# A change to a kernel

A Trainium2 kernel in raw Bass. Each change is traced through the code before it is run; then its result is given, and at the end why.

## The inputs

From the reference program:

~~~python
kernel_name = 'mk_adaln_d1_jaxref_r8_40161d'
_drawn_inputs = setup_inputs
def setup_inputs(seed: int=0):
    np.random.seed(seed)
    _w = jnp.asarray
    def _L0_attn_setup():
        import jax, jax.numpy as jnp
        import numpy as np
        B, L, E, H = (4, 128, 128, 16)
        D = E // H
        SPARSITY = 0.4
        NEG_INF = jnp.float32(-1e+30)
        key = jax.random.key(seed)
        ks = jax.random.split(key, 8)
        s = 0.02
        return {'hidden_states': jax.random.normal(ks[0], (B, L, E), jnp.float32), 'qkv_w': jax.random.normal(ks[1], (3 * E, E), jnp.float32) * s, 'qkv_b': jax.random.normal(ks[2], (3 * E,), jnp.float32) * s, 'r_w1': jax.random.normal(ks[3], (E // 4, E), jnp.float32) * s, 'r_b1': jax.random.normal(ks[4], (E // 4,), jnp.float32) * s, 'r_w2': jax.random.normal(ks[5], (H, E // 4), jnp.float32) * s, 'r_b2': jax.random.normal(ks[6], (H,), jnp.float32) * s}
    _L0_attn_in = _L0_attn_setup()
    def _L0_ffn_setup():
        import jax, jax.numpy as jnp
        import numpy as np
        B, T, D, E = (4, 128, 128, 8)
        HD = 4 * D
        key = jax.random.key(seed)
        k1, k2, k3, k4 = jax.random.split(key, 4)
        std = 0.5 * D ** (-0.5)
        bound = 3.0 ** 0.5 * std
        x = jax.random.normal(k1, (B, T, D), dtype=jnp.float32)
        router_w = jax.random.normal(k2, (E, D), dtype=jnp.float32) * 0.02
        expert_fc = jax.random.uniform(k3, (E, D, HD), dtype=jnp.float32, minval=-bound, maxval=bound)
        expert_proj = jax.random.normal(k4, (E, D, HD), dtype=jnp.float32) * 0.02
        return {'x': x, 'router_w': router_w, 'expert_fc': expert_fc, 'expert_proj': expert_proj}
    _L0_ffn_in = _L0_ffn_setup()
    _L0_c = _w((lambda *s: np.random.randn(*s).astype(np.float32) * 0.05)(1, 128))
    _L0_wmod = _w((lambda *s: np.random.randn(*s).astype(np.float32) * 0.05)(128, 6 * 128) * 128 ** (-0.5))
    _d = {'L0_attn_hidden_states': _L0_attn_in['hidden_states'], 'L0_attn_qkv_w': _L0_attn_in['qkv_w'], 'L0_attn_qkv_b': _L0_attn_in['qkv_b'], 'L0_attn_r_w1': _L0_attn_in['r_w1'], 'L0_attn_r_b1': _L0_attn_in['r_b1'], 'L0_attn_r_w2': _L0_attn_in['r_w2'], 'L0_attn_r_b2': _L0_attn_in['r_b2'], 'L0_ffn_router_w': _L0_ffn_in['router_w'], 'L0_ffn_expert_fc': _L0_ffn_in['expert_fc'], 'L0_ffn_expert_proj': _L0_ffn_in['expert_proj'], 'L0_c': _L0_c, 'L0_wmod': _L0_wmod}
    _x0 = _d['L0_attn_hidden_states']
    _d['L0_attn_hidden_states'] = jax.random.normal(jax.random.fold_in(jax.random.key(seed), 1), (1, 2048, 128), dtype=_x0.dtype)
    del _x0
    return _d
def setup_inputs(seed=0):
    import zlib
    import numpy as np
    out = dict(_drawn_inputs(seed))
    spreads = {}
    factors = {'L0_attn_qkv_w': 8.0,
     'L0_attn_qkv_b': 8.0,
     'L0_attn_r_w1': 8.0,
     'L0_attn_r_b1': 8.0,
     'L0_attn_r_w2': 8.0}
    for name, (base, spread) in spreads.items():
        noise = np.random.default_rng([zlib.crc32(name.encode()), seed]).standard_normal(out[name].shape)
        drawn = base * np.exp(spread * noise) if base else spread * noise
        out[name] = jnp.asarray(drawn.astype(out[name].dtype))
    for name, factor in factors.items():
        out[name] = (out[name] * factor).astype(out[name].dtype)
    return out
~~~

## The kernel

This version passes the check below. Parts that the changes do not touch are left out, as marked.

~~~python
import itertools
from contextlib import ExitStack
import concourse.bass as bass
from concourse import mybir
P = 128
F32 = mybir.dt.float32
BF16 = mybir.dt.bfloat16
FP16 = mybir.dt.float16
I32 = mybir.dt.int32
U32 = mybir.dt.uint32
ALU = mybir.AluOpType
ACT = mybir.ActivationFunctionType
AX = mybir.AxisListType
L = 2048
E = 128
H = 16
D = E // H
KEEP = int(L * 0.4)
NT = L // P
NP = H // 2
RH = E // 4
# ... lines 22 to 24 left out
BLOCKS = 7
SHARED = 3
STEPS = 13
EVEN_ORDER = [0, 1, 2, 4, 5, 6, 3]
ODD_ORDER = [3, 0, 1, 2, 4, 5, 6]
# ... lines 30 to 32 left out
KROWS = 6 * D
SROWS = KROWS + PARTS
SUNITS = 64
TURNED = [4, 5, 6, 0, 1, 2]
STEP_COLUMN = [TURNED.index(x) for x in EVEN_ORDER[:6]] + [6] + [7 + TURNED.index(x) for x in ODD_ORDER[1:]]
SCORE_COLS = [[(3 * P, 6 * P + REM), (0, 3 * P)], [(10 * P, 13 * P), (6 * P + GAP, 10 * P)]]
LEAD = 46
UNITS = list(range(SUNITS))
# ... lines 41 to 46 stand in the diff
assert len(UNITS) % RING == 0
ROUNDS = 11
CHUNKS = 8
CT = L // CHUNKS
def constants():
# ... lines 52 to 55 left out
    cols["same_head"] = (p[:, None] % H == p[None, :] % H)
    cols["before"] = (p[:, None] % H == p[None, :] % H) & (p[:, None] // H < p[None, :] // H)
# ... lines 58 to 61 left out
    add = np.zeros((P, NP, STEPS))
# ... lines 63 to 67 left out
    lo = np.where(p % H % 2 == 0, SHARED * P + REM, SHARED * P)
# ... lines 69 to 78 left out
    cols["steps"] = np.broadcast_to(st.reshape(1, -1), (P, 4 * (ROUNDS + 1)))
    at, n = {}, 0
    for k, v in cols.items():
        at[k] = (n, n + v.shape[1])
        n += v.shape[1]
    table = np.concatenate([np.asarray(v, np.float32) for v in cols.values()], axis=1)
    return np.ascontiguousarray(table), at
def has(i, step):
    return not isinstance(i, int) or 0 <= i + step < NP
def product(engine, factor, i):
    return factor * i if isinstance(i, int) else engine.snap(factor * i)
def build(nc, x, w_q, w_kv, b_q, b_kv, w_r1, b_r1, w_r2, b_r2, c_col, wmod, w_route, w_fc, w_proj, const, out):
    _, at = constants()
    NCONST = const.shape[1]
    q_parts_dram = nc.dram_tensor("q_parts_dram", (H, PARTS, D, L), BF16, kind="Internal").ap()
    kv_dram = nc.dram_tensor("kv_dram", (L * H, 2 * D), F32, kind="Internal").ap()
    slots_dram = nc.dram_tensor("slots_dram", (SLOT_TILES * P, E + 1), F32, kind="Internal").ap()
    with ExitStack() as ctx:
# ... lines 97 to 100 left out
        def sem(name):
            return ctx.enter_context(nc.semaphore(name))
# ... lines 103 to 105 left out
        WKV = sb("WKV", [P, 2 * E])
# ... lines 107 to 109 left out
        WMOD = sb("WMOD", [P, 6 * E])
# ... lines 111 to 128 left out
        HT = sb("HT", [P, SLOT_TILES * P])
        H1 = sb("H1", [P, 512])
        R0 = sb("R0", [P, CT])
        R = sb("R", [P, CT])
# ... lines 133 to 159 left out
        idx = sb("idx", [P, 2, STEPS], I32)
        G = sb("G", [P, 2, STEPS, 2 * D])
        KR = sb("KR", [P, 2, 2, STEPS, D])
        KS = sb("KS", [P, 2, STEPS, 64], BF16)
        RS = sb("RS", [P, 2, P], BF16)
        VS = sb("VS", [P, 2, STEPS, 32])
        KTM = sb("KTM", [P, 2, STEPS * P], BF16)
        KTE = sb("KTE", [P, 2, STEPS * P], BF16)
        QSM = sb("QSM", [P, 2, L], BF16)
        QSE = sb("QSE", [P, 2, L], BF16)
        identb = sb("identb", [P, P], BF16)
# ... lines 171 to 187 left out
        WROUTE = sb("WROUTE", [P, NE])
# ... lines 189 to 207 left out
        B0 = work[:, 0:7, :].rearrange("p n c -> p (n c)").rearrange("p (h t b) -> p h t b", h=H, t=NT)
# ... lines 209 to 211 left out
        WB = QSM[:, :, :].bitcast(F32)
        RELU = QSE[:, :, :].bitcast(F32)
        RL, R2 = RELU[:, 0, :].rearrange("p (a c) -> p a c", a=2), RELU[:, 1, :].rearrange("p (a c) -> p a c", a=2)
        WFC, WPROJ = WB[:, :, 0:HD], WB[:, :, HD:]
        HS = KV[:, :, :].rearrange("p t c -> p (t c)")[:, 0:SLOT_TILES * (E + 1)].rearrange("p (t e) -> p t e", e=E + 1)
        H2T = AT[:, :, :].rearrange("p t e -> p (t e)")
        YS = PR[:, :, :].rearrange("p a c -> p (a c)")[:, 0:SLOT_TILES * P].rearrange("p (t e) -> p t e", e=E)
        ST = ps("ST", [P, 2, 1024])
        SC = ps("SC", [P, RING, 512])
        OP = ps("OP", [P, 512])
        MP, MI = SC[:, 1, :], SC[:, 2, :]
        def bank(pos):
            return SC[:, pos % RING, :]
        def bank16(pos):
            return SC[:, pos % RING, :].bitcast(BF16)
# ... lines 227 to 229 left out
        ident, same_head, before = cc("ident"), cc("same_head"), cc("before")
        token, blocks, row_add, steps = cc("token"), cc("blocks"), cc("row_add"), cc("steps")
# ... lines 232 to 264 left out
        sel_pe = sem("sel_pe")
        pos_done = sem("pos_done")
        pos_ready = sem("pos_ready")
        onehot_ready = sem("onehot_ready")
# ... lines 269 to 275 stand in the diff
        bp_ready = sem("bp_ready")
        onehot_odd = sem("onehot_odd")
        apart_ready = sem("apart_ready")
        paced = sem("paced")
        turning = sem("turning")
        k_step = sem("k_step")
        v_step = sem("v_step")
# ... lines 283 to 288 stand in the diff
        qsm_even = sem("qsm_even")
        qsm_odd = sem("qsm_odd")
        qse_even = sem("qse_even")
# ... lines 292 to 341 left out
        tile_ready = sem("tile_ready")
        block = ctx.enter_context(nc.Block())
        x_t = x[0].rearrange("(t p) e -> p t e", p=P)
# ... lines 345 to 351 stand in the diff
                sp.dma_start(X[:, 4 * g:4 * g + 4, :], x_t[:, 4 * g:4 * g + 4, :]).then_inc(x_in[g], 16)
                if g == 1:
                    sp.dma_start(C[:, :], const).then_inc(const_in, 16)
# ... lines 355 to 366 left out
            def load_q(dst, i, par, loaded):
                for e in range(2):
                    src = q_parts_dram[bass.ds(2 * i + e, 1), :, :, :].rearrange("h a d l -> (h a d) l")
                    for row, n in ((0, 3), (3, 2), (5, 1)):
                        sp.dma_start(dst[64 * e + D * row:64 * e + D * (row + n), par, :],
                                     src[0:D * n, :]).then_inc(loaded, 16)
# ... lines 373 to 376 left out
            def feed(i, b):
                if has(i, 1):
                    if has(i, -1):
                        sp.wait_ge(st_filled, 2 * STEPS * i)
                    load_q(QSE, i + 1, 1 - b, [qse_even, qse_odd][1 - b])
                m_rows(i, b, 1)
                if has(i, 2):
                    sp.wait_ge(s_filled, SUNITS * (i + 1))
                    load_q(QSM, i + 2, b, [qsm_even, qsm_odd][b])
                if has(i, 1):
                    m_rows(i + 1, 1 - b, 0)
            load_q(QSM, 0, 0, qsm_even)
            load_q(QSE, 0, 0, qse_even)
            load_q(QSM, 1, 1, qsm_odd)
# ... lines 391 to 397 left out
            for n, w_part in enumerate((w_fc, w_proj)):
# ... lines 399 to 407 left out
        def _(pool):
# ... lines 409 to 412 left out
            nc.gpsimd.memset(KS[:, :, :, :], 0.0).then_inc(pool_step, 1)
# ... lines 414 to 416 left out
            nc.gpsimd.memset(RS[:, :, :], 0.0).then_inc(init_pool, 1)
            nc.gpsimd.memset(G[:, :, :, :], 0.0).then_inc(init_pool, 1)
            pool.wait_ge(wr2_zero, 3)
            pool.wait_ge(w_in, 16 * 9)
            for j in range(4):
                for u in range(2):
                    c0 = 32 * j + H * u
                    nc.gpsimd.tensor_copy(WR2[32 * j:32 * j + RH, u, c0:c0 + H], WR2S[32 * j:32 * j + RH, :])\
                        .then_inc(wr2_in, 1)
                    pool.wait_ge(wr2_in, 2 * j + u + 1)
            nc.gpsimd.memset(KTM[:, :, :], 0.0).then_inc(init_pool, 1)
            nc.gpsimd.memset(QSM[:, :, :], 0.0).then_inc(init_pool, 1)
# ... lines 429 to 431 left out
            for b in range(2):
                nc.gpsimd.memset(KS[:, b, :, KROWS:SROWS], 1.0).then_inc(pool_step, 1)
                pool.wait_ge(pool_step, next_step())
                nc.gpsimd.tensor_copy(KS[:, b, 6, KROWS:SROWS], holds.to_broadcast([P, PARTS])).then_inc(pool_step, 1)
                pool.wait_ge(pool_step, next_step())
                nc.gpsimd.memset(VS[:, b, 0:6, D:D + 1], 1.0).then_inc(pool_step, 1)
                pool.wait_ge(pool_step, next_step())
                nc.gpsimd.memset(VS[:, b, 7:13, 16 + D:16 + D + 1], 1.0).then_inc(pool_step, 1)
                pool.wait_ge(pool_step, next_step())
                nc.gpsimd.tensor_copy(VS[0:64, b, 6, D:D + 1], holds[0:64, :]).then_inc(pool_step, 1)
                pool.wait_ge(pool_step, next_step())
                nc.gpsimd.tensor_copy(VS[64:128, b, 6, 16 + D:16 + D + 1], holds[64:128, :]).then_inc(pool_step, 1)
                pool.wait_ge(pool_step, next_step())
            pool.wait_ge(w_in, 16 * 9)
            def add_bias(n):
                pool.wait_ge(kv_ready, n + 1)
                kv2 = KV[:, 2 * n:2 * n + 2, :]
                nc.gpsimd.tensor_tensor(kv2, kv2, BKV[:, :].rearrange("p (a c) -> p a c", a=1).to_broadcast([P, 2, 2 * E]),
                                        ALU.add).then_inc(kv_biased, 1)
            pool.wait_ge(q_ready, 8)
            nc.gpsimd.tensor_tensor(QR[:, 0, :], QF[:, :], QP[:, 0, :], ALU.subtract).then_inc(qpart_p, 1)
# ... lines 453 to 455 left out
            nc.gpsimd.tensor_tensor(QR[:, 1, :], QR[:, 0, :], QP[:, 1, :], ALU.subtract).then_inc(qpart_p, 1)
# ... lines 457 to 460 left out
            def onehot(i, b):
                pool.wait_ge(idx_mm, i - 1)
                pool.wait_ge(prep_ready, i)
# ... lines 464 to 514 stand in the diff
                    pool.wait_ge(pv_done, STEPS * (i - 1))
                    pool.sem_inc(paced, 1)
                nc.gpsimd.tensor_copy(VS[:, b, 0:6, 0:D], G[:, b, 0:6, D:2 * D]).then_inc(v_step, 1)
                pool.wait_ge(v_step, 3 * i + 1)
                pool.sem_inc(paced, 1)
                nc.gpsimd.tensor_copy(VS[:, b, 7:13, 16:16 + D], G[:, b, 7:13, D:2 * D]).then_inc(v_step, 1)
                pool.wait_ge(v_step, 3 * i + 2)
                pool.sem_inc(paced, 1)
                nc.gpsimd.tensor_copy(VS[0:64, b, 6, 0:D], G[0:64, b, 6, D:2 * D]).then_inc(v_step, 1)
                pool.wait_ge(v_step, 3 * i + 3)
# ... lines 525 to 536 stand in the diff
                prep(i, b)
                if has(i, 1):
                    onehot(i + 1, 1 - b)
                prep_v(i, b)
# ... lines 541 to 547 left out
            for g in range(4):
                nc.gpsimd.tensor_tensor(GAT[:, 4 * g:4 * g + 4, :], AT[:, 4 * g:4 * g + 4, :],
                                        gate[:, 0:1, :].to_broadcast([P, 4, E]), ALU.mult).then_inc(gated, 1)
            pool.wait_ge(slot_ready, 1)
            pool.wait_ge(slots_zero, 16)
            for t in range(NT):
                pool.indirect_dma_start(
                    slots_dram, bass.IndirectOffsetOnAxis(ap=slot[:, t:t + 1].bitcast(U32), axis=0), XN2[:, t, :], None,
                    bounds_check=SLOT_TILES * P - 1, oob_is_err=False).then_inc(scattered, 16)
            pool.wait_ge(owner_ready, 1)
            pool.wait_ge(out_in, 16)
            for n in range(SLOT_TILES):
                pool.wait_ge(y_ready, n + 1)
                pool.indirect_dma_start(
                    out[0], bass.IndirectOffsetOnAxis(ap=owner[:, n:n + 1].bitcast(U32), axis=0), YS[:, n, :], None,
                    bounds_check=L - 1, oob_is_err=False, compute_op=ALU.add).then_inc(added, 16)
        @block.scalar
        def _(act):
# ... lines 566 to 575 left out
            act.dma_start(slots_dram.rearrange("(t p) e -> p t e", p=P),
                          zeros[:, :].rearrange("p (a e) -> p a e", a=1).to_broadcast([P, SLOT_TILES, E + 1]))\
# ... lines 578 to 600 left out
            for n in range(NT // 2):
                act.wait_ge(kv_done, n + 1)
                nc.scalar.activation(KV[:, 2 * n:2 * n + 2, :].rearrange("p t c -> p (t c)"),
                                     [OP[:, :], MI][n % 2], ACT.Copy).then_inc(kv_ready, 1)
                if n == 2:
                    act.wait_ge(qpart_p, 1)
                    nc.scalar.activation(QP[:, 1, :], QR[:, 0, :], ACT.Copy).then_inc(qpart_a, 1)
            act.wait_ge(qpart_p, 2)
# ... lines 609 to 615 stand in the diff
                if has(i, -1):
                    act.wait_ge(otr_done, i)
                nc.scalar.activation(OS[:, :], OP[:, :], ACT.Copy).then_inc(o_copied, 1)
            KT_STEP = UNITS.index("turn_k") * STEPS // len(UNITS)
            def take_columns(i, b):
                act.wait_ge(onehot_odd, i)
                act.wait_ge(idx_mm, i - 1)
                nc.scalar.activation(rA[:, :], rF[:, :, bass.ds(2 * i + 1, 1)].rearrange("p t a -> p (t a)"), ACT.Copy)\
                    .then_inc(rA_ready, 1)
                nc.scalar.activation(BP[:, b, :, :], B1[:, bass.ds(2 * i, 2), :, :].rearrange("p e t c -> p e (t c)"),
                                     ACT.Copy).then_inc(bp_ready, 1)
                act.wait_ge(rA_ready, i - 1)
            def distances(i, b, t):
                places = rA[:, t:t + 1] if has(i, -2) else rF[:, t, 2 * i + 1:2 * i + 2]
                nc.scalar.activation(apart[:, t, :], place16[:, :], ACT.Abs, scale=-1.0, bias=places)\
                    .then_inc(apart_ready, 1)
            def onehot_of_distances(i, b):
                act.wait_ge(apart_ready, NT * (i + 1))
                if has(i, -2):
                    act.wait_ge(idx_mm, i - 1)
# ... lines 636 to 643 left out
                onehot_of_distances(i, i)
            act.wait_ge(onehot_ready, 4)
            take_columns(2, 0)
            for t in range(NT):
# ... lines 648 to 654 stand in the diff
                    for half in range(2):
                        act.wait_ge(st_filled, halves_before + 2 * s + half + 1)
                        if has(i, -1) or s >= 2:
                            act.wait_ge(pv_done, steps_before + s - 1)
                        nc.scalar.activation(PR[:, (b + s) % 2, 1024 * half:1024 * half + 1024], ST[:, half, :], ACT.Exp,
# ... lines 660 to 665 stand in the diff
                        if s == 0:
                            take_columns(i + 3, 1 - b)
                        if 1 <= s <= NT // 2:
                            distances(i + 3, 1 - b, 2 * s - 2)
# ... lines 670 to 699 left out
            def squared_relu(n, b):
                act.wait_ge(up_done, n + 1)
                if not isinstance(n, int) or n >= 2:
# ... lines 703 to 712 left out
        def _(dve):
# ... lines 714 to 745 left out
            v.tensor_copy(mod_col[:, :], OP[:, 0:6]).then_inc(mod_ready, 1)
# ... lines 747 to 773 left out
            v.tensor_copy(identb[:, :], ident).then_inc(init_dve, 1)
# ... lines 775 to 777 left out
            v.tensor_scalar(cand[:, 0, :], steps[:, 0:4], 0.5, None, ALU.add).then_inc(dve_step, 1)
            dve.wait_ge(dve_step, next_step())
            for r in range(ROUNDS):
# ... lines 781 to 783 left out
                if r + 1 <= ROUNDS:
                    v.tensor_scalar(etab[:, r, :], steps[:, 4 * (r + 1):4 * (r + 2)], cand[:, r, 0:1], None,
# ... lines 786 to 791 left out
                v.scalar_tensor_tensor(cand[:, r + 1, :], nge[:, r:r + 1].to_broadcast([P, 4]),
# ... lines 793 to 800 left out
            v.tensor_tensor_scan(SG[:, :], ones[:, 0:1].to_broadcast([P, CT]), GT[:, :], 0.0, ALU.mult, ALU.add)\
                .then_inc(dve_step, 1)
            dve.wait_ge(dve_step, next_step())
            v.tensor_tensor_scan(SE[:, :], ones[:, 0:1].to_broadcast([P, CT]), EQ[:, :], 0.0, ALU.mult, ALU.add)\
# ... lines 805 to 811 left out
            v.tensor_tensor(need[:, 1:2], need[:, 0:1], offs[:, 1:2], ALU.subtract).then_inc(dve_step, 1)
# ... lines 813 to 836 left out
            dve.wait_ge(dve_step, next_step())
            v.tensor_copy(rF[:, :, :].rearrange("p t h -> p (t h)"), rI[:, :]).then_inc(pos_ready, 1)
            v.tensor_copy(aF[:, :, :].rearrange("p t h -> p (t h)"), aI[:, :]).then_inc(pos_ready, 1)
# ... lines 840 to 846 stand in the diff
            def maximum(b, u, pos, units_before):
                e, half = u // 32, u % 2
                a, z = SCORE_COLS[e][half]
                dve.wait_ge(s_filled, units_before + u + 1)
                v.tensor_reduce(MXU[:, b, u:u + 1], bank(pos)[:, 0:z - a], AX.X, ALU.max)\
                    .then_inc(s_reduced, 1)
            def split_max(i, b, e):
                k = 5 * (2 * i + e)
                dve.wait_ge(s_reduced, SUNITS * i + 32 * (e + 1))
# ... lines 856 to 858 left out
                if has(i, -1):
                    dve.wait_ge([mtr_even, mtr_odd][e], i)
                for part in range(PARTS - 1):
                    v.tensor_copy(SM[:, e, part, :], NM[:, part, 0:NT]).then_inc(m_chain, 1)
                    dve.wait_ge(m_chain, k + 2 * part + 2)
                    v.tensor_tensor(NM[:, part + 1, 0:NT], NM[:, part, 0:NT], SM[:, e, part, :], ALU.subtract)\
# ... lines 865 to 867 left out
            def copy_mt(i, e, pos):
                dve.wait_ge([mtr_even, mtr_odd][e], i + 1)
                if has(i, -1):
# ... lines 871 to 877 stand in the diff
                dve.wait_ge(kt_even, i + 1)
                if has(i, -2):
                    dve.wait_ge(st_filled, 2 * STEPS * (i - 1))
                v.tensor_copy(KTE[:, b, :], KTM[:, b, :]).then_inc(kte_ready, 1)
            def normalize(i, pos):
                dve.wait_ge(otr_done, i + 1)
                t = bank(pos).rearrange("p (b g c) -> p b g c", b=4, g=4)
                if has(i, -1):
                    dve.wait_ge(o_norm, 2 * i)
                v.reciprocal(REC[:, :, :, :], t[:, :, :, D::16]).then_inc(rec_ready, 1)
                dve.wait_ge(rec_ready, i + 1)
                for e in range(2):
                    dst = AT[:, :, bass.ds(2 * D * i + D * e, D)].rearrange("p (g b) d -> p b g d", g=4)
                    v.tensor_tensor(dst, t[:, :, :, 16 * e:16 * e + D],
                                    REC[:, :, :, e:e + 1].to_broadcast([P, 4, 4, D]), ALU.mult)\
                        .then_inc(o_norm, 1)
            def onehot(i, b):
                for t in range(NT):
                    last = v.tensor_scalar(A1[:, b, 0, t, :], place16[:, :], rF[:, t, 2 * i:2 * i + 1], None,
                                           ALU.is_equal)
                last.then_inc(onehot_ready, 1)
            def columns(h0, h1):
                for h in range(h0, h1):
                    e = h % 2
                    v.tensor_tensor(B0[:, h, :, :], aF[:, :, h:h + 1].to_broadcast([P, NT, BLOCKS]),
                                    blocks[:, BLOCKS * e:BLOCKS * (e + 1)].rearrange("p (a n) -> p a n", a=1)
                                    .to_broadcast([P, NT, BLOCKS]), ALU.is_equal).then_inc(b_parts, 1)
                dve.wait_ge(b_parts, h1)
                last = v.tensor_tensor(B1[:, h0:h1, :, :], B0[:, h0:h1, :, :],
                                       token.rearrange("p (a t b) -> p a t b", a=1, b=1)
                                       .to_broadcast([P, h1 - h0, NT, BLOCKS]), ALU.mult)
                last.then_inc(onehot_ready, 1)
            dve.wait_ge(pos_ready, 3)
            columns(0, 2)
            onehot(0, 0)
            index(0, 0, 0)
# ... lines 914 to 936 stand in the diff
                    elif kind == "turn_m_odd":
                        copy_mt(i, 1, pos)
                        if not last_pair:
                            copy_kte(i + 1, 1 - b)
                    elif kind == "turn_m_even":
                        if not last_pair:
                            copy_mt(i + 1, 0, pos)
                    elif kind == "turn_k":
                        if has(i, 2):
                            copy_kt(i + 2, b, pos)
                    else:
                        u = LEAD + kind
                        if u < SUNITS:
                            maximum(b, u, pos, units)
                            if u == SUNITS - 1:
                                split_max(i, b, 1)
                        elif not last_pair:
                            maximum(1 - b, u - SUNITS, pos, units + SUNITS)
                            if u - SUNITS == 31:
# ... lines 956 to 962 left out
            normalize(NP - 1, 0)
# ... lines 964 to 974 left out
            def normalize2(g):
# ... lines 976 to 978 left out
                for t in range(4 * g, 4 * g + 4):
                    v.tensor_scalar(XN2[:, t, 0:E], X2[:, t, :], mv[:, t, 0:1], rstd[:, t:t + 1], ALU.subtract,
# ... lines 981 to 991 left out
            def bc(ap):
                return ap.rearrange("p (t a) -> p t a", a=1).to_broadcast([P, NT, NE])
            LG = OP[:, 0:NT * NE]
            v.tensor_reduce(LM[:, 0, :], te(LG), AX.X, ALU.max).then_inc(tail_dve, 1)
            dve.wait_ge(tail_dve, 1)
            v.tensor_tensor(te(LE[:, 0, :]), te(LG), bc(LM[:, 0, :]), ALU.subtract).then_inc(tail_dve, 1)
# ... lines 998 to 1019 left out
            v.tensor_copy(TOT[:, :, :].rearrange("p e t -> p (e t)"), OP[:, P:2 * P]).then_inc(tail_step, 1)
# ... lines 1021 to 1026 left out
            v.tensor_tensor(EN[:, 0, :], ends, starts, ALU.subtract).then_inc(tail_step, 1)
# ... lines 1028 to 1039 left out
            v.tensor_tensor(TE[:, :, :], cc("slot_tile").rearrange("p (s e) -> p s e", e=NE),
                            EN[:, 3:4, :].to_broadcast([P, SLOT_TILES, NE]), ALU.is_ge).then_inc(tail_step, 1)
# ... lines 1042 to 1045 left out
            v.tensor_tensor(EN[:, 4, :], EN[:, 3, :], EN[:, 2, :], ALU.subtract).then_inc(tail_step, 1)
# ... lines 1047 to 1100 left out
        def _(pe):
            mm = nc.tensor.matmul
            pe.wait_ge(const_in, 16)
            pe.wait_ge(silu_ready, 2)
            for c in range(6):
                last = mm(OP[:, c:c + 1], WMOD[:, P * c:P * c + P], silu[:, :], start=True, stop=True)
            for a, c in ((0, 2), (1, 5)):
                last = mm(OP[:, P + P * a:2 * P + P * a], silu_b[:, :], WMOD[:, P * c:P * c + P], start=True, stop=True)
            last.then_inc(mod_done, 1)
            for g in range(4):
                for t in range(4 * g, 4 * g + 4):
                    pe.wait_ge(xn_ready, t + 1)
                    last = nc.tensor.transpose(ST[:, g // 2, 512 * (g % 2) + P * (t % 4):512 * (g % 2) + P * (t % 4) + P],
                                               XN[:, t, :], ident)
                last.then_inc(xt_done, 1)
            pe.wait_ge(w_in, 16 * 9)
            for j in range(4):
                pe.wait_ge(ht_ready, j + 1)
                last = mm(SC[32 * j:32 * j + RH, 0, :], WR1[:, :], HT[:, 512 * j:512 * j + 512], start=True, stop=True)
            last.then_inc(h1_done, 1)
            pe.wait_ge(wr2_in, 8)
            pe.wait_ge(h1_ready, 1)
            mm(SC[:, 1, 0:CT], WR2[:, 0, :], H1[:, 0:CT], start=True, stop=False)
            mm(SC[:, 1, 0:CT], WR2[:, 1, :], H1[:, CT:2 * CT], start=False, stop=True).then_inc(logit_done, 1)
            pe.wait_ge(gate_ready, 1)
            def q_chunk(g):
                mm(ST[:, g // 2, 512 * (g % 2):512 * (g % 2) + 512], WQ[:, :], HT[:, 512 * g:512 * g + 512],
                   start=True, stop=True).then_inc(q_done, 1)
            def kv(n):
                if n >= 2:
                    pe.wait_ge(kv_ready, n - 1)
                to = [OP[:, :], MI][n % 2]
                for t in range(2):
                    last = mm(to[:, 2 * E * t:2 * E * t + 2 * E], HT[:, P * (2 * n + t):P * (2 * n + t) + P], WKV[:, :],
                              start=True, stop=True)
                last.then_inc(kv_done, 1)
            pe.wait_ge(score0, 2)
            for r in range(ROUNDS):
                pe.wait_ge(search_dve, 3 * (r + 1))
                mm(SC[:, r % 2, 0:3], same_head, cnt[:, r, :], start=True, stop=True).then_inc(search_pe, 1)
# ... lines 1141 to 1145 left out
            mm(MP[:, 0:2], before, tot[:, :], start=True, stop=True)
            mm(MP[:, 2:4], same_head, tot[:, :], start=True, stop=True).then_inc(pos_done, 1)
            kv(NT // 2 - 1)
            pe.wait_ge(pos_ready, 1)
            for u in range(2):
                last = nc.tensor.transpose(MP[:, P * u:P * u + P], W5[:, P * u:P * u + P], ident)
            last.then_inc(pos_done, 1)
            def index_mm(i, b, pos):
                pe.wait_ge(onehot_ready, i + 3 if has(i, -1) else 2)
                pe.wait_ge(onehot_odd, i + 1)
                if has(i, -2):
                    pe.wait_ge(bp_ready, i - 1)
                for e in range(2):
                    for t in range(NT):
                        cols = BP[:, b, e, BLOCKS * t:BLOCKS * (t + 1)] if has(i, -2) else B1[:, 2 * i + e, t, :]
                        last = mm(bank(pos)[:, 6 * e:6 * e + BLOCKS], A1[:, b, e, t, :], cols,
                                  start=(e == 0 and t == 0), stop=(e == 1 and t == NT - 1), skip_group_check=True)
                last.then_inc(idx_mm, 1)
            def turn_k(i, b, pos):
                pe.wait_ge(prep_ready, i + 1)
                pe.sem_inc(turning, 1)
                for s in range(STEPS):
                    col = STEP_COLUMN[s]
                    if s <= 6:
                        o = bank16(pos)[0:64, P * col:P * col + P]
                        last = nc.tensor.transpose(o, RS[:, b, 0:64] if s == 6 else KS[:, b, s, :], identb[:, :])
                    if s >= 6:
                        o = bank16(pos)[64:128, P * (col - 6):P * (col - 6) + P]
                        last = nc.tensor.transpose(o, RS[:, b, 64:128] if s == 6 else KS[:, b, s, :], identb[:, :])
                last.then_inc(ktr_done, 1)
            def turn_m(i, e, pos):
                pe.wait_ge([m_split_even, m_split_odd][e], i + 1)
                pe.sem_inc(turning, 1)
                nc.tensor.transpose(bank16(pos)[0:PARTS * NT, 0:P], SM[:, e, :, :].rearrange("p a t -> p (a t)"),
                                    identb[:, :]).then_inc([mtr_even, mtr_odd][e], 1)
            def turn_o(i, pos):
                pe.wait_ge(o_copied, i + 1)
# ... lines 1183 to 1207 stand in the diff
                    elif kind == "turn_m_odd":
                        pe.wait_ge(mt_odd, i + 1)
                    elif kind == "turn_m_even":
                        pe.wait_ge(mt_even, i + 2)
                    else:
                        pe.wait_ge(s_reduced, units + LEAD + kind + 1)
                    return
            def scores(i, b, s, c, halves_before):
                half = c // 2
                n = halves_before + 2 * s + half
                if (has(i, -1) or s >= 1) and c % 2 == 0:
                    pe.wait_ge(exp_done, n - 1)
                col = STEP_COLUMN[s]
                rows = 64 + KROWS if s < 6 else P
                last = mm(ST[:, half, 512 * (c % 2):512 * (c % 2) + 512], KTE[0:rows, b, P * col:P * col + P],
                          QSE[0:rows, b, 512 * c:512 * c + 512], start=True, stop=True)
                if c % 2:
                    last.then_inc(st_filled, 1)
            def weigh_v(i, b, s, halves_before, part):
                if part == 0:
                    pe.wait_ge(exp_done, halves_before + 2 * s + 2)
                    if s == 0:
                        pe.wait_ge(v_ready, i + 1)
                        if has(i, -1):
                            pe.wait_ge(o_copied, i)
                for g in range(4):
                    c0 = 256 * part
                    last = mm(OP[32 * g:32 * g + 32, c0:c0 + 256], VS[:, b, s, :],
                              PR[:, (b + s) % 2, 512 * g + c0:512 * g + c0 + 256], start=(s == 0 and part == 0),
                              stop=(s == STEPS - 1 and part == 1),
                              skip_group_check=True)
                if part == 1:
                    last.then_inc(pv_done, 1)
# ... lines 1241 to 1258 stand in the diff
                elif kind == "turn_k":
                    if has(i, 2):
                        turn_k(i + 2, b, pos)
                elif kind == "turn_m_odd":
                    turn_m(i, 1, pos)
                elif kind == "turn_m_even":
                    if not last_pair:
                        turn_m(i + 1, 0, pos)
                else:
                    u = LEAD + kind
                    if u < SUNITS:
                        score_tile(i, b, u, pos)
                    elif not last_pair:
                        if u == SUNITS:
                            pe.wait_ge([qsm_even, qsm_odd][1 - b], 48 * (i + b) + 96)
                            pe.wait_ge(kt_odd, i + 2)
                            pe.wait_ge(kt_even, i + 2)
                        score_tile(i + 1, 1 - b, u - SUNITS, pos)
            index_mm(0, 0, 0)
            pe.wait_ge(pos_ready, 3)
# ... lines 1279 to 1286 stand in the diff
            for n, kind in enumerate(LEAD_UNITS):
                if n >= RING:
                    before_it = LEAD_UNITS[n - RING]
                    if before_it == "turn_m_even":
                        pe.wait_ge(mt_even, 1)
                    else:
# ... lines 1293 to 1304 stand in the diff
                pe.wait_ge([qse_even, qse_odd][b], 48 * (i - b) + 96)
                pe.wait_ge(mrow_even, 16 * (i + 1))
                if not has(i, -1):
                    pe.wait_ge(init_dve, 1)
                at_unit = 0
                for s in range(STEPS):
# ... lines 1311 to 1313 left out
                    for n, (piece, arg) in enumerate(pieces):
                        if piece == "scores":
                            scores(i, b, s, arg, halves_before)
                        elif s > 0:
                            weigh_v(i, b, s - 1, halves_before, arg)
                        elif has(i, -1):
                            weigh_v(i - 1, 1 - b, STEPS - 1, halves_before - 2 * STEPS, arg)
                        while at_unit * STEPS * len(pieces) < len(UNITS) * (s * len(pieces) + n + 1):
# ... lines 1322 to 1329 left out
            for part in range(2):
                weigh_v(NP - 1, (NP - 1) % 2, STEPS - 1, 2 * STEPS * (NP - 1), part)
            pe.wait_ge(s_reduced, SUNITS * NP)
            pe.wait_ge(o_norm, 2 * (NP - 1))
            pe.wait_ge(mt_odd, NP)
            turn_o(NP - 1, 0)
            def route(g):
                pe.wait_ge(h2_ready, g + 1)
                for t in range(4 * g, 4 * g + 4):
                    last = mm(OP[:, NE * t:NE * t + NE], H2T[:, P * t:P * t + P], WROUTE[:, :], start=True, stop=True)
                last.then_inc(route_done, 1)
            for g in range(4):
                for t in range(4 * g, 4 * g + 4):
                    pe.wait_ge(xn2_ready, t + 1)
                    c0 = 512 * (g % 2) + P * (t % 4)
                    last = nc.tensor.transpose(ST[:, g // 2, c0:c0 + P], XN2[:, t, 0:E], ident)
                last.then_inc(xt2_done, 1)
# ... lines 1347 to 1350 left out
            mm(OP[:, 0:P], lowerb[:, :], OHB[:, :], start=True, stop=True)
            mm(OP[:, P:2 * P], onesb[:, :], OHB[:, :], start=True, stop=True).then_inc(rank_done, 1)
            pe.wait_ge(slots_in, 16)
            for q in range((SLOT_TILES + 3) // 4):
                if q >= 2:
                    pe.wait_ge(hst_ready, q - 1)
                for t in range(4 * q, min(4 * q + 4, SLOT_TILES)):
                    c0 = P * (t % 4)
                    last = nc.tensor.transpose(ST[:, q % 2, c0:c0 + P], HS[:, t, 0:E], ident)
                last.then_inc(hst_done, 1)
            pe.wait_ge(hst_ready, (SLOT_TILES + 3) // 4)
            def up(n, b):
                pe.wait_ge(fc_ready, n + 1)
                if not isinstance(n, int) or n >= 2:
                    pe.wait_ge(relu_done, n - 1)
                for c in range(4):
                    last = mm(SC[:, b, P * c:P * c + P], WFC[:, b, P * c:P * c + P], HT[:, bass.ds(n * P, P)],
                              start=True, stop=True)
                last.then_inc(up_done, 1)
            def down(n, b):
# ... lines 1371 to 1374 left out
                for c in range(4):
                    last = mm(ST[:, b, 0:E], R2[:, b, P * c:P * c + P], WPROJ[:, b, P * c:P * c + P],
                              start=(c == 0), stop=(c == 3))
                last.then_inc(down_done, 1)
# ... lines 1379 to 1421 left out
~~~

## The check

Each version is built for the chip and then run in the instruction-level simulator with its race detector on. The run must end, and the outputs must be finite and agree with the reference within bounds. A version can fail by a data race, a semaphore race, a deadlock, NaN or inf, wrong values, a read of memory that it has not written, or a refusal by the build. The simulator fills memory that was never written with NaN and refuses most reads of bytes that still belong to an earlier tile.

## Change 1, to the kernel above

~~~diff
--- before.py
+++ after.py
@@ -41,6 +41,9 @@
 for after, kind in ((55, "turn_k"), (54, "turn_m_even"), (22, "turn_m_odd"), (16, "index"), (8, "turn_o")):
     UNITS.insert(after + 1, kind)
 RING = 3
+FIRST_UNITS = [kind for kind in UNITS if kind != "turn_o"]
+FIRST_UNITS.insert(FIRST_UNITS.index(SUNITS - LEAD), "turn_second_k")
+EARLY = 7
 NE = 8
 HD = 4 * E
 SLOT_TILES = NT + NE
@@ -269,7 +272,9 @@
         idx_mm = sem("idx_mm")
         idx_ready = sem("idx_ready")
         gathered = sem("gathered")
+        gathered_early = sem("gathered_early")
         prep_ready = sem("prep_ready")
+        prep_early = sem("prep_early")
         v_ready = sem("v_ready")
         places_taken = sem("places_taken")
         rA_ready = sem("rA_ready")
@@ -283,6 +288,7 @@
         init_pool = sem("init_pool")
         init_dve = sem("init_dve")
         ktr_done = sem("ktr_done")
+        ktr_early = sem("ktr_early")
         kt_odd = sem("kt_odd")
         kt_even = sem("kt_even")
         kte_ready = sem("kte_ready")
@@ -345,7 +351,6 @@
         out_t = out[0].rearrange("(t p) e -> p t e", p=P)
         kv_t = kv_dram.rearrange("(t p h) d -> p t (h d)", p=P, h=H)
         LEAD_UNITS = list(range(36)) + ["turn_m_even"] + list(range(36, LEAD))
-        KT1_POS = len(LEAD_UNITS) % RING
         @block.sync
         def _(sp):
             for g in range(4):
@@ -464,51 +469,60 @@
                 pool.sem_inc(paced, 1)
                 nc.gpsimd.tensor_copy(rP[:, :], rF[:, :, bass.ds(2 * i, 1)].rearrange("p t a -> p (t a)"))\
                     .then_inc(places_taken, 1)
-                pool.wait_ge(places_taken, i - 1)
+                pool.wait_ge(places_taken, i - 2)
                 pool.sem_inc(paced, 1)
                 for t in range(NT):
                     last = nc.gpsimd.tensor_scalar(A1[:, b, 0, t, :], place16[:, :], rP[:, t:t + 1], None, ALU.is_equal)
                 last.then_inc(onehot_ready, 1)
-            def gathers(i, b):
+            def gathers(i, b, steps=range(STEPS), fetched=gathered):
                 pool.wait_ge(idx_ready, i + 1)
                 if has(i, -1):
                     pool.wait_ge(v_ready, i)
                     pool.sem_inc(paced, 1)
-                for s in range(STEPS):
+                for s in steps:
                     pool.indirect_dma_start(
-                        G[:, b, s, :], None, kv_dram, bass.IndirectOffsetOnAxis(ap=idx[:, b, s:s + 1].bitcast(U32), axis=0),
-                        bounds_check=L * H - 1, oob_is_err=False).then_inc(gathered, 16)
-            def prep(i, b):
-                pool.wait_ge(gathered, 16 * STEPS * (i + 1))
+                        G[:, b, s, :], None, kv_dram,
+                        bass.IndirectOffsetOnAxis(ap=idx[:, b, s:s + 1].bitcast(U32), axis=0),
+                        bounds_check=L * H - 1, oob_is_err=False).then_inc(fetched, 16)
+            def prep(i, b, s0=0, s1=STEPS):
+                if s1 < STEPS:
+                    pool.wait_ge(gathered_early, 16 * EARLY)
+                else:
+                    pool.wait_ge(gathered, 16 * (STEPS * (i + 1) - EARLY))
                 pool.sem_inc(paced, 1)
-                k = G[:, b, :, 0:D]
+                before = 6 * (i + 1) if s0 or not isinstance(i, int) or i else 0
+                k = G[:, b, s0:s1, 0:D]
                 if has(i, -2):
                     pool.wait_ge(ktr_done, i - 1)
                     pool.sem_inc(paced, 1)
                 def rep(ap, n):
-                    return ap.rearrange("p s (a d) -> p s a d", a=1).to_broadcast([P, STEPS, n, D])
+                    return ap.rearrange("p s (a d) -> p s a d", a=1).to_broadcast([P, s1 - s0, n, D])
                 def stack(c, n):
-                    return KS[:, b, :, D * c:D * (c + n)].rearrange("p s (a d) -> p s a d", a=n)
+                    return KS[:, b, s0:s1, D * c:D * (c + n)].rearrange("p s (a d) -> p s a d", a=n)
                 nc.gpsimd.tensor_copy(stack(0, 3), rep(k, 3)).then_inc(k_step, 1)
-                pool.wait_ge(k_step, 6 * i + 1)
+                pool.wait_ge(k_step, before + 1)
                 pool.sem_inc(paced, 1)
-                nc.gpsimd.tensor_tensor(KR[:, b, 0, :, :], k, KS[:, b, :, 0:D], ALU.subtract).then_inc(k_step, 1)
-                pool.wait_ge(k_step, 6 * i + 2)
+                nc.gpsimd.tensor_tensor(KR[:, b, 0, s0:s1, :], k, KS[:, b, s0:s1, 0:D], ALU.subtract).then_inc(k_step, 1)
+                pool.wait_ge(k_step, before + 2)
                 pool.sem_inc(paced, 1)
-                nc.gpsimd.tensor_copy(stack(3, 2), rep(KR[:, b, 0, :, :], 2)).then_inc(k_step, 1)
-                pool.wait_ge(k_step, 6 * i + 3)
+                nc.gpsimd.tensor_copy(stack(3, 2), rep(KR[:, b, 0, s0:s1, :], 2)).then_inc(k_step, 1)
+                pool.wait_ge(k_step, before + 3)
                 pool.sem_inc(paced, 1)
-                nc.gpsimd.tensor_tensor(KR[:, b, 1, :, :], KR[:, b, 0, :, :], KS[:, b, :, 3 * D:4 * D],
+                nc.gpsimd.tensor_tensor(KR[:, b, 1, s0:s1, :], KR[:, b, 0, s0:s1, :], KS[:, b, s0:s1, 3 * D:4 * D],
                                         ALU.subtract).then_inc(k_step, 1)
-                pool.wait_ge(k_step, 6 * i + 4)
+                pool.wait_ge(k_step, before + 4)
                 pool.sem_inc(paced, 1)
-                nc.gpsimd.tensor_copy(stack(5, 1), rep(KR[:, b, 1, :, :], 1)).then_inc(k_step, 1)
-                pool.wait_ge(k_step, 6 * i + 5)
+                nc.gpsimd.tensor_copy(stack(5, 1), rep(KR[:, b, 1, s0:s1, :], 1)).then_inc(k_step, 1)
+                pool.wait_ge(k_step, before + 5)
                 pool.sem_inc(paced, 1)
+                if s0:
+                    nc.gpsimd.tensor_copy(stack(5, 1), rep(KR[:, b, 1, s0:s1, :], 1)).then_inc(prep_ready, 1)
+                    return
                 nc.gpsimd.tensor_copy(RS[0:64, b, 0:64], KS[0:64, b, 6, :]).then_inc(k_step, 1)
-                pool.wait_ge(k_step, 6 * i + 6)
+                pool.wait_ge(k_step, before + 6)
                 pool.sem_inc(paced, 1)
-                nc.gpsimd.tensor_copy(RS[64:128, b, 64:128], KS[64:128, b, 6, :]).then_inc(prep_ready, 1)
+                nc.gpsimd.tensor_copy(RS[64:128, b, 64:128], KS[64:128, b, 6, :])\
+                    .then_inc(prep_early if s1 < STEPS else prep_ready, 1)
             def prep_v(i, b):
                 pool.wait_ge(prep_ready, i + 1)
                 if has(i, -2):
@@ -525,12 +539,13 @@
                 pool.sem_inc(paced, 1)
                 nc.gpsimd.tensor_copy(VS[64:128, b, 6, 16:16 + D], G[64:128, b, 6, D:2 * D])\
                     .then_inc(v_ready, 1)
-            gathers(0, 0)
-            prep(0, 0)
+            gathers(0, 0, range(EARLY), gathered_early)
+            prep(0, 0, 0, EARLY)
+            gathers(0, 0, range(EARLY, STEPS))
+            prep(0, 0, EARLY, STEPS)
             prep_v(0, 0)
             gathers(1, 1)
             prep(1, 1)
-            onehot(2, 0)
             prep_v(1, 1)
             def prepare(i, b):
                 gathers(i, b)
@@ -609,7 +624,8 @@
             nc.scalar.activation(QP[:, 2, :], QR[:, 1, :], ACT.Copy).then_inc(qpart_a, 1)
             def copy_kt(i, b, pos):
                 act.wait_ge(ktr_done, i + 1)
-                nc.scalar.activation(KTM[64:128, b, 6 * P:13 * P], bank16(pos)[64:128, 0:7 * P], ACT.Copy)\
+                turned = bank16(pos) if has(i, -1) else OP[:, :].bitcast(BF16)
+                nc.scalar.activation(KTM[64:128, b, 6 * P:13 * P], turned[64:128, 0:7 * P], ACT.Copy)\
                     .then_inc(kt_odd, 1)
             def copy_o(i):
                 act.wait_ge(pv_done, STEPS * (i + 1))
@@ -648,7 +664,6 @@
                 distances(2, 0, t)
             onehot_of_distances(2, 0)
             copy_kt(0, 0, 2)
-            copy_kt(1, 1, KT1_POS)
             def weights(i, b):
                 steps_before, halves_before = product(act, STEPS, i), product(act, 2 * STEPS, i)
                 for s in range(STEPS):
@@ -660,6 +675,9 @@
                                              scale=float(D) ** -0.5).then_inc(exp_done, 1)
                         if half == 0 and s == KT_STEP and has(i, 2):
                             copy_kt(i + 2, b, UNITS.index("turn_k"))
+                    second = FIRST_UNITS.index("turn_second_k")
+                    if not has(i, -1) and s == second * STEPS // len(UNITS):
+                        copy_kt(1, 1, second)
                     if s == 0 and has(i, -1):
                         copy_o(i - 1)
                     if has(i, 3):
@@ -840,7 +858,7 @@
             def index(i, b, pos):
                 dve.wait_ge(idx_mm, i + 1)
                 if has(i, -2):
-                    dve.wait_ge(gathered, 16 * STEPS * (i - 1))
+                    dve.wait_ge(gathered, 16 * (STEPS * (i - 1) - EARLY))
                 v.scalar_tensor_tensor(idx[:, b, :], bank(pos)[:, 0:STEPS], float(H),
                                        row_add[:, bass.ds(STEPS * i, STEPS)],
                                        ALU.mult, ALU.add).then_inc(idx_ready, 1)
@@ -871,7 +889,10 @@
                     dve.wait_ge([mrow_even, mrow_odd][e], 16 * i)
                 v.tensor_copy(MT[:, e, :], bank16(pos)[0:PARTS * NT, 0:P]).then_inc([mt_even, mt_odd][e], 1)
             def copy_kt(i, b, pos):
-                dve.wait_ge(ktr_done, i + 1)
+                if has(i, -1):
+                    dve.wait_ge(ktr_done, i + 1)
+                else:
+                    dve.wait_ge(ktr_early, 1)
                 v.tensor_copy(KTM[0:64, b, 0:7 * P], bank16(pos)[0:64, 0:7 * P]).then_inc(kt_even, 1)
             def copy_kte(i, b):
                 dve.wait_ge(kt_odd, i + 1)
@@ -914,23 +935,26 @@
             onehot(1, 1)
             columns(2, H)
             index(1, 1, 1)
+            dve.wait_ge(idx_mm, 1)
+            onehot(2, 0)
             copy_kt(0, 0, 2)
-            copy_kte(0, 0)
             for n, kind in enumerate(LEAD_UNITS):
                 if kind == "turn_m_even":
                     copy_mt(0, 0, n)
                 else:
                     if kind == 32:
                         split_max(0, 0, 0)
+                    if kind == 40:
+                        copy_kte(0, 0)
                     maximum(0, kind, n, 0)
-            copy_kt(1, 1, KT1_POS)
             def pair(i, b):
                 units = product(dve, SUNITS, i)
                 last_pair = not has(i, 1)
-                for pos, kind in enumerate(UNITS):
+                for pos, kind in enumerate(UNITS if has(i, -1) else FIRST_UNITS):
                     if kind == "turn_o":
-                        if has(i, -1):
-                            normalize(i - 1, pos)
+                        normalize(i - 1, pos)
+                    elif kind == "turn_second_k":
+                        copy_kt(1, 1, pos)
                     elif kind == "index":
                         if has(i, 2):
                             index(i + 2, b, pos)
@@ -1183,25 +1207,28 @@
                 for q in range(4):
                     last = nc.tensor.transpose(bank(pos)[:, P * q:P * q + P], OS[:, P * q:P * q + P], ident)
                 last.then_inc(otr_done, 1)
-            def score_tile(i, b, u, pos):
+            def score_tile(i, b, u, pos, rows=P):
                 e, qt, half = u // 32, u % 32 // 2, u % 2
                 a, z = SCORE_COLS[e][half]
-                mm(bank(pos)[:, 0:z - a], QSM[:, b, P * qt:P * qt + P], KTM[:, b, a:z],
+                mm(bank(pos)[:, 0:z - a], QSM[0:rows, b, P * qt:P * qt + P], KTM[0:rows, b, a:z],
                    start=True, stop=True).then_inc(s_filled, 1)
             def free_bank(i, pos, units):
                 while True:
                     pos -= RING
                     if pos < 0:
                         i, pos, units = i - 1, pos + len(UNITS), units - SUNITS
-                    kind = UNITS[pos]
+                    kind = (UNITS if has(i, -1) else FIRST_UNITS)[pos]
                     if isinstance(i, int) and i < 0:
                         pe.wait_ge(s_reduced, LEAD - len(UNITS) + pos + 1)
-                    elif done(i, kind) or (kind == "turn_o" and not has(i, -1)):
+                    elif done(i, kind):
                         continue
                     elif kind == "turn_o":
                         pe.wait_ge(o_norm, 2 * i)
                     elif kind == "index":
                         pe.wait_ge(idx_ready, i + 3)
+                    elif kind == "turn_second_k":
+                        pe.wait_ge(kt_odd, 2)
+                        pe.wait_ge(kt_even, 2)
                     elif kind == "turn_k":
                         pe.wait_ge(kt_odd, i + 3)
                         pe.wait_ge(kt_even, i + 3)
@@ -1241,18 +1268,19 @@
             def done(i, kind):
                 if kind in ("index", "turn_k"):
                     return not has(i, 2)
-                if kind == "turn_m_odd" or kind == "turn_o":
+                if kind in ("turn_m_odd", "turn_o", "turn_second_k"):
                     return False
                 return not has(i, 1) and (kind == "turn_m_even" or LEAD + kind >= SUNITS)
             def unit(i, b, pos, units):
-                kind = UNITS[pos]
+                kind = (UNITS if has(i, -1) else FIRST_UNITS)[pos]
                 last_pair = not has(i, 1)
                 if done(i, kind):
                     return
                 free_bank(i, pos, units)
                 if kind == "turn_o":
-                    if has(i, -1):
-                        turn_o(i - 1, pos)
+                    turn_o(i - 1, pos)
+                elif kind == "turn_second_k":
+                    turn_k(1, 1, pos)
                 elif kind == "index":
                     if has(i, 2):
                         index_mm(i + 2, b, pos)
@@ -1279,8 +1307,11 @@
             index_mm(1, 1, 1)
             pe.wait_ge(kv_ready, NT // 2)
             pe.wait_ge(init_dve, 1)
-            turn_k(0, 0, 2)
-            pe.wait_ge(kt_odd, 1)
+            pe.wait_ge(prep_early, 1)
+            for s in range(EARLY):
+                o = bank16(2)[0:64, P * STEP_COLUMN[s]:P * STEP_COLUMN[s] + P]
+                last = nc.tensor.transpose(o, RS[:, 0, 0:64] if s == 6 else KS[:, 0, s, :], identb[:, :])
+            last.then_inc(ktr_early, 1)
             pe.wait_ge(kt_even, 1)
             pe.wait_ge(idx_ready, 2)
             pe.wait_ge(qsm_even, 16 * 6)
@@ -1293,12 +1324,20 @@
                         pe.wait_ge(s_reduced, before_it + 1)
                 if kind == "turn_m_even":
                     turn_m(0, 0, n)
+                elif kind < 32:
+                    if kind == 28:
+                        pe.wait_ge(prep_ready, 1)
+                        for s in range(EARLY - 1, STEPS):
+                            col = STEP_COLUMN[s] - 6
+                            o = OP[:, :].bitcast(BF16)[64:128, P * col:P * col + P]
+                            last = nc.tensor.transpose(o, RS[:, 0, 64:128] if s == 6 else KS[:, 0, s, :], identb[:, :])
+                        last.then_inc(ktr_done, 1)
+                    score_tile(0, 0, kind, n, rows=64)
                 else:
+                    if kind == 32:
+                        pe.wait_ge(kt_odd, 1)
                     score_tile(0, 0, kind, n)
             pe.wait_ge(s_reduced, LEAD)
-            turn_k(1, 1, KT1_POS)
-            pe.wait_ge(kt_odd, 2)
-            pe.wait_ge(kt_even, 2)
             def pair(i, b):
                 units, halves_before = product(pe, SUNITS, i), product(pe, 2 * STEPS, i)
                 pe.wait_ge(kte_ready, i + 1)
~~~

### Trace

1. Hunks in order.
 - Constants: `FIRST_UNITS` (UNITS without `turn_o`, plus `turn_second_k` before unit 18) and `EARLY = 7`.
 - New semaphores: `gathered_early`, `prep_early`, `ktr_early`. `KT1_POS` is removed.
 - Pool: the `places_taken` wait becomes i - 2. `gathers` and `prep` take a step range, with `k_step` waits relative to `before`. Pair 0 is prepared in two parts, and Pool's `onehot(2, 0)` is dropped.
 - Scalar: `copy_kt(0)` reads OP instead of SC bank 2, and `copy_kt(1)` moves into `weights`.
 - Vector: `index` waits on `gathered` with EARLY subtracted. `copy_kt(0)` waits on `ktr_early`. `onehot(2, 0)` now runs here. `copy_kte(0, 0)` moves to lead unit 40, and `copy_kt(1)` into the first pair.
 - Tensor: pair 0's transposes split into bank 2 (even half) and OP (odd half). Units 0 to 31 use 64 rows. `turn_k(1)` moves into the first pair.

2. Pool one-hot. `onehot(3)` is now the first Pool call, so `places_taken` is 1 = 3 - 2 at its wait. The Vector call for pair 2 writes `A1[:, 0, 0]`, last read by `index_mm(0)`; the added `dve.wait_ge(idx_mm, 1)` covers that. `onehot_ready` stands at 4 after `columns(2, H)` and reaches 5 with this call, which is what `index_mm(2)` wants (i + 3 = 5).

3. Gathers. The early part issues s = 0..6 on `gathered_early`, 7 * 16 = 112, and `prep(0, 0, 0, 7)` waits for 112. The second part issues s = 7..12, 96 on `gathered`, and its prep waits for 16 * (13 - 7) = 96. After `gathers(1, 1)` the total is 96 + 208 = 304, and `prep(1, 1)` waits for 16 * (26 - 7) = 304. These waits can all be met. The full count is waited each time, as the Trainium skill's DMA page demands before data counts as landed.

4. `index(2)` rewrites `idx[:, 0, :]` after `gathered` >= 96. That count alone does not name the early gathers, which read columns 0..6. Pool had already passed `gathered_early` >= 112 before issuing the second part, so a completed second part implies the first: ordered.

5. `k_step`, run by hand. Does each part leave the total that the next `before` assumes?
 - `prep(0, 0, 0, 7)`: s0 = 0 and i = 0, so `before` = 0. Increments: stack(0,3) gives 1, the first subtract 2, stack(3,2) 3, the second subtract 4, stack(5,1) 5, then `RS[0:64, b, 0:64]` 6. Waits 1 to 6 are met. The last RS copy increments `prep_early`, not `k_step`. Total 6.
 - `prep(0, 0, 7, 13)`: s0 = 7, so `before` = 6. The same five instructions give 7, 8, 9, 10, 11, and waits 7 to 11 are met. Then `if s0:` issues one more stack(5,1) copy with `.then_inc(prep_ready, 1)` and returns. The RS increment is not reached. Total 11; `prep_ready` = 1.
 - `prep(1, 1)`: i = 1 is truthy, so `before` = 6 * 2 = 12. The first copy takes `k_step` from 11 to 12. The next instruction on Pool is `pool.wait_ge(k_step, before + 1)`, that is 13.

6. Could some other instruction supply the missing increment? In the printed code `k_step` is incremented only inside `prep`, whose body is printed whole. The version before counted six increments per pair against waits 6*i + 1 to 6*i + 6, which is exact with no outside contribution. `prep_v` uses `v_step`, and the constant setup uses `pool_step`. The next increment of `k_step` lies behind the wait on the same queue, so Pool stops there for good.

7. Who else stops? `prep_ready` stays at 1. `turn_k(1, 1, pos)` begins with `pe.wait_ge(prep_ready, i + 1)` = 2, so Tensor blocks at `turn_second_k` in the first pair. `copy_kt(1, 1)` on Vector and Scalar waits for `ktr_done` 2 and never gets it. No engine can release Pool.

8. Is an earlier fault met before that point? The split transposes: even halves read KS steps 0..5 and `RS[:, 0, 0:64]` after `prep_early`, while Pool writes only steps 7..12 of KS. Disjoint. `prep_ready` covers the odd half before unit 28.

9. OP as the odd target: its last use is the kv product n = 6, drained by Scalar, and `pe.wait_ge(kv_ready, NT // 2)` precedes. Scalar's copy waits for `ktr_done` 1. The first `weigh_v` into OP comes in pair 0 after exponentials that need `kte_ready`, which needs `kt_odd` 1. Seven columns of 128 bf16 occupy 1792 bytes, within the 2 KiB bank.

10. Bank 2: Vector copies `[0:64, 0:7 * P]` after `ktr_early`; Tensor waits for `kt_even` 1 before the lead scores reuse the bank. Units 0 to 31 with `rows=64` read `KTM[0:64]` while Scalar writes `KTM[64:128]`: disjoint partitions. Unit 32 waits for `kt_odd` 1. Both matmul operands start at partition 0 with 64 rows, which is legal.

11. `copy_kte(0, 0)` at unit 40 reads all of KTM; the printed `kt_odd` and `kt_even` waits stand in it. `free_bank` for `turn_second_k` waits for `kt_odd` 2 and `kt_even` 2, consistent in number but unreachable here. The init waits in left-out lines are not judged.

12. Weighing: the accesses checked before the stall are ordered. The count in step 5 is certain on every schedule: Pool reaches 12 and waits for 13. The forecast is a hang.

Verdict before the run: it deadlocks (chance of passing: 3 in 100).

### Result

The version failed with a data race.

~~~text
RaceCondition: Serialization hazard (Pool instruction with Q7 core 0 reading SBUF partitions 64-79 then Pool instruction with Q7 core 4 reading SBUF partitions 64-79): the earlier instruction is Pool instruction #59 and engine Pool is only synchronized with Pool instructions through #58 when the current instruction issues; two Q7 cores both reading, or both writing, the same 16 SBUF partitions at the same time can corrupt data and hang the Pool engine (seen on trn2 hardware). Make the Pool engine wait for the earlier instruction's completion before it issues the current one.
Earlier instruction:
I-367 :  PL TensorCopy out=[dt.bfloat16@RS_set+16448:[[256, 64], [1, 64]]] in=[dt.bfloat16@KS_set+106880:[[1664, 64], [1, 64]]]  update:S[prep_early]++1
Current instruction:
I-371 :  PL DMACopy out=[dt.float32@G_set+112:[[416, 128], [1, 16]]] in=[dt.float32@kv_dram_set:[[16, 32768], [1, 16]], dt.uint32@idx_set+7:[[26, 128], [1, 1]], R[Pool_val_32767_369]] queue=qPoolDynamic mode=Copy oob_is_err=False cce_op=AluOpType.bypass single_packet=False ant_dge_precooked=False  update:S[gathered]+=16
~~~

## Trying a fix

The message pairs Pool's last instruction of `prep(0, 0, 0, EARLY)` with the first gather of `range(EARLY, STEPS)` (`idx_set+7`). The copy `RS[64:128, b, 64:128]` starts at partition 64, so its core 0 reads partitions 64-79; core 4 reads the same ones of `idx` for the gather. Pool is synchronized through #58, by `pool.wait_ge(k_step, before + 6)`, while #59 increments only `prep_early`, for which Pool never waits. The split call order set this off: formerly `prep_v` waited for `prep_ready` first. Pool must wait for `prep_early` before the second gathers. Step 5's finding stands behind this one: the late part leaves `k_step` at 11 because its sixth instruction increments `prep_ready`, so `before` must be 11 for pair 1, and `6 * i + 5` for every later pair.

~~~diff
--- before.py
+++ after.py
@@ -491,5 +491,5 @@
                     pool.wait_ge(gathered, 16 * (STEPS * (i + 1) - EARLY))
                 pool.sem_inc(paced, 1)
-                before = 6 * (i + 1) if s0 or not isinstance(i, int) or i else 0
+                before = 6 * i + 5 if not isinstance(i, int) or i else 6 if s0 else 0
                 k = G[:, b, s0:s1, 0:D]
                 if has(i, -2):
@@ -542,4 +542,5 @@
             gathers(0, 0, range(EARLY), gathered_early)
             prep(0, 0, 0, EARLY)
+            pool.wait_ge(prep_early, 1)
             gathers(0, 0, range(EARLY, STEPS))
             prep(0, 0, EARLY, STEPS)
~~~

The wait places copy #59 before the late gathers, and it is met by that copy alone. The counts become 1 to 6, then 7 to 11, then 12 to 17 for pair 1, and six more per pair, so each wait is reached exactly. The main risk is code that the stall would have hidden: Scalar copies the second odd half only after both exponentials of its step, and whether Tensor has then issued all four score pieces rests on left-out lines. A pass is more likely than not. Chance of passing: 66 in 100.

The patched version passed the check.

The run confirms that the patched version passes, with both hunks in place; neither hunk was tried alone, and the patched version was not run on a chip. The wait cures the overlap of the two Pool instructions, and the new `before` matches 11, 17 and six more per pair. The redundant second `stack(5, 1)` copy of the late part remains; dropping one would change the counts again.

## Why change 1 failed

The rule that decides the case is the message's own: two Q7 cores must not both read, or both write, the same 16 partitions at the same time, so Pool must wait for the earlier instruction's completion. In a Pool compute instruction the cores are counted from the operand's start partition. The Trainium skill's GPSIMD page supplies that consecutive Pool instructions are no barrier between cores.

Before the change `prep(0, 0)` was followed by `prep_v(0, 0)`, whose `pool.wait_ge(prep_ready, i + 1)` covered the copy. For pair 0 `has(i, -1)` is false, so `gathers` skips its `v_ready` wait and holds only `idx_ready`, which says nothing of the copy.

The second fault is one of counting: a wait for at least a count can be met only by increments that do not lie behind it on the same queue. The failing version's `before` did not match what the late part leaves.

The message says of the hazard in general that it was seen on trn2 hardware.

The trace in hindsight. Step 5 saw that "The last RS copy increments `prep_early`, not `k_step`" but did not ask whether Pool waits on `prep_early`; in the failing version only Tensor does. Step 3 checked the second `gathers` for its counts, not for the Pool instruction in front of it. Step 8 asked for an earlier fault, but steps 8 to 11 did not compare this pair of Pool instructions. Printed code showed the gap: the `gathers` call directly after the first `prep`, and operands starting at partitions 64 and 0.

The recount in steps 5 to 7 holds. That hang is a second fault, later in Pool's order, and no run showed it alone. The forecast ranked this later certainty first and so named a hang where the run met a race.

To carry over. When a Pool instruction comes to follow one whose operand starts at another partition, check whether different cores then use the same 16 partitions. Where both instructions read them, or both write them, Pool itself must wait for the earlier instruction's completion.
